# A change to a kernel

A Trainium2 kernel in raw Bass. Each change is traced through the code before it is run; then its result is given, and at the end why.

## The inputs

From the reference program:

~~~python
kernel_name = 'mk_adj_resnorm_d1_adj_r2_b730fe'
_drawn_inputs = setup_inputs
def setup_inputs(seed: int=0):
    np.random.seed(seed)
    _w = jnp.asarray
    def _rec_inputs():
        import jax
        import jax.numpy as jnp
        _gk = jax.random.key(seed)
        x = -0.001003 + 1 * jax.random.normal(jax.random.fold_in(_gk, 1), (8192, 128), jnp.float32)
        _w = (1.0 + jnp.arange(8192, dtype=jnp.float32)) ** (-0.5)
        _w = _w / _w.mean()
        _pij = jnp.clip(0.000488281 * _w[:, None] * _w[None, :], 0.0, 1.0)
        _a = jax.random.uniform(jax.random.fold_in(_gk, 2), (8192, 8192)) < _pij
        _af = _a.astype(jnp.float32)
        _af = _af * jax.random.uniform(jax.random.fold_in(_gk, 3), (8192, 8192), jnp.float32, 0.05, 0.999999)
        adj = _af
        return (x, adj)
    x, adj = _rec_inputs()
    def _L0_gnn_setup():
        import jax, jax.numpy as jnp
        import numpy as np
        N = 3072
        HID = 128
        T = 350
        DENSITY = 0.05
        key = jax.random.key(seed)
        k1, k2, k3, k4, k5, k6 = jax.random.split(key, 6)
        h = jax.random.normal(k1, (N, HID), dtype=jnp.float32)
        a = jax.random.uniform(k2, (N, N), dtype=jnp.float32)
        mask = jax.random.uniform(k3, (N, N)) < DENSITY
        adj = jnp.where(mask, a, 0.0)
        simlar = jax.random.normal(k4, (N, N), dtype=jnp.float32)
        s = 1.0 / np.sqrt(HID)
        W_proj = jax.random.uniform(k5, (HID, HID), minval=-s, maxval=s, dtype=jnp.float32)
        b_proj = jnp.zeros((HID,), dtype=jnp.float32)
        W_gcn = jax.random.uniform(k6, (HID, HID), minval=-s, maxval=s, dtype=jnp.float32)
        b_gcn = jnp.zeros((HID,), dtype=jnp.float32)
        return {'h': h, 'adj': adj, 'simlar': simlar, 'W_proj': W_proj, 'b_proj': b_proj, 'W_gcn': W_gcn, 'b_gcn': b_gcn}
    _L0_gnn_all = _L0_gnn_setup()
    _L0_gnn_in = {k: v for k, v in _L0_gnn_all.items() if k in ('W_proj', 'b_proj', 'W_gcn', 'b_gcn')}
    del _L0_gnn_all
    return {'x': x, 'adj': adj, 'L0_gnn_W_proj': _L0_gnn_in['W_proj'], 'L0_gnn_b_proj': _L0_gnn_in['b_proj'], 'L0_gnn_W_gcn': _L0_gnn_in['W_gcn'], 'L0_gnn_b_gcn': _L0_gnn_in['b_gcn']}
def setup_inputs(seed=0):
    import zlib
    import numpy as np
    out = dict(_drawn_inputs(seed))
    spreads = {'L0_gnn_b_proj': (0.0, 0.1), 'L0_gnn_b_gcn': (0.0, 0.1)}
    factors = {}
    for name, (base, spread) in spreads.items():
        noise = np.random.default_rng([zlib.crc32(name.encode()), seed]).standard_normal(out[name].shape)
        drawn = base * np.exp(spread * noise) if base else spread * noise
        out[name] = jnp.asarray(drawn.astype(out[name].dtype))
    for name, factor in factors.items():
        out[name] = (out[name] * factor).astype(out[name].dtype)
    return out
~~~

## The kernel

This version passes the check below.

~~~python
from contextlib import ExitStack
import concourse.bass as bass
import concourse.mybir as mybir
from concourse.alu_op_type import AluOpType as ALU
F32 = mybir.dt.float32
BF16 = mybir.dt.bfloat16
I32 = mybir.dt.int32
ACT = mybir.ActivationFunctionType
AX = mybir.AxisListType
TOP = 350
EPS = 1e-5
D = 128
GROUP = 512
TILES = GROUP // D
CHUNK = 1024
QUARTER = CHUNK // 4
WIDE = 2 * CHUNK
RUN = WIDE // 4
BLOCKS = CHUNK // D
STRIPS = GROUP // 32
FEW = STRIPS // TILES
HALF = GROUP // 2
A_RING = 3
T_RING = 4
SYNC_ROWS = 1
FOLD_ROWS = 4
FOLDS = 128 // FOLD_ROWS
PRE_BEHIND, G_BEHIND = 2, 7
LARGEST = 3.4028234663852886e38
FIRST_TANH = 17
G_EARLY = 13
LEAD = 2
WARM = 10
STEP_BITS = 30
def build(nc, x, adj, w_proj, b_proj, w_gcn, b_gcn, eye, same_row, same_fold, fold, out):
    N = x.shape[0]
    GROUPS = N // GROUP
    CHUNKS = N // CHUNK
    WIDES = N // WIDE
    ROW_TILES = N // D
    ALL = GROUPS * CHUNKS
    ALL_WIDE = GROUPS * WIDES
    LAST = ALL - CHUNKS
    RELU_AT, TURN_AT, FINISH_AT = CHUNKS // 4 + 1, CHUNKS // 2, 3 * CHUNKS // 4
    X_STEPS = N // GROUP
    COUNTS = (GROUPS - 1) * WIDES
    by_fold = [not (n % WIDES == WIDES - 1) for n in range(COUNTS)]
    fold_index = [by_fold[:n].count(True) for n in range(COUNTS + 1)]
    BY_ACT = 2 * (COUNTS - fold_index[COUNTS])
    PER_TWO = 2 * by_fold[:2 * WIDES].count(False)
    PAIRS = (GROUPS - 1) // 2
    assert BY_ACT > PAIRS * PER_TWO
    assert CHUNKS % 4 == 0 and GROUPS >= 4
    ctx = ExitStack()
    with ctx:
        def sb(name, shape, dt=F32):
            return ctx.enter_context(nc.sbuf_tensor(name, shape, dt))
        def sem(name):
            return ctx.enter_context(nc.semaphore(name))
        a_tiles = sb("a_tiles", [D, A_RING, STRIPS, RUN])
        t_tiles = sb("t_tiles", [D, T_RING, BLOCKS * GROUP])
        g_sb = sb("g_sb", [D, CHUNKS, BLOCKS, D])
        junk_sb = sb("junk", [D, (STRIPS - FEW) * QUARTER // 2])
        junk = junk_sb[:, :].bitcast(BF16).rearrange("p (i n) -> p i n", n=QUARTER)
        x_sb = sb("x_sb", [D, GROUP])
        feat = sb("feat", [D, GROUP])
        y_sb = sb("y_sb", [D, GROUP])
        o_sb = sb("o_sb", [D, GROUP])
        eye_sb = sb("eye_sb", [D, D])
        fold_sb = sb("fold_sb", [D, FOLDS])
        fold_bf = sb("fold_bf", [D, FOLDS], BF16)
        bp_sb = sb("bp_sb", [D, 1])
        bg_sb = sb("bg_sb", [D, 1])
        stats = sb("stats", [D, TILES, 6])
        mean = sb("mean", [D, TILES])
        diff = sb("diff", [D, TILES])
        m2 = sb("m2", [D, TILES])
        var_eps = sb("var_eps", [D, TILES])
        rstd = sb("rstd", [D, TILES])
        minus_half = sb("minus_half", [D, TILES])
        a_count = sb("a_count", [D, CHUNKS, 2])
        f_count = sb("f_count", [D, COUNTS])
        s_count = sb("s_count", [D, BY_ACT])
        bound = sb("bound", [D, 2 + GROUPS - 1 + PAIRS + 1])
        bound_max = sb("bound_max", [D, 3])
        bound_all = sb("bound_all", [1, 3])
        over_i = sb("over_i", [1, 1], I32)
        x_all = g_sb[:, :, :, :].rearrange("p (w u) b d -> p w (u b) d", u=2)
        wp_sb = junk_sb[:, 0:D]
        wg_sb = junk_sb[:, D:2 * D]
        x_t = (feat, y_sb, o_sb, x_sb)
        same_row_sb, same_fold_sb = t_tiles[:, 0, 0:D], t_tiles[:, 0, D:2 * D]
        h2_t = t_tiles[:, T_RING - 1, :].rearrange("p (s m q r) -> p s m q r", s=2, q=4, r=32)
        acc = ctx.enter_context(nc.psum_tensor("acc", [D, 2, GROUP], F32))
        work = ctx.enter_context(nc.psum_tensor("work", [D, 6, GROUP], F32))
        last_acc = (acc[:, (GROUPS - 1) % 2, 0:HALF], work[:, 5, 0:HALF])
        late_banks = (work[:, 4, :], acc[:, 1, :], work[:, 5, :], work[:, 3, :])
        def g_bank(m):
            return acc[:, m % 2, :] if m < X_STEPS - 4 else late_banks[m - X_STEPS + 4]
        warm_set = sem("warm_set")
        eye_loaded = sem("eye_loaded")
        proj_loaded = sem("proj_loaded")
        gcn_loaded = sem("gcn_loaded")
        consts_loaded = sem("consts_loaded")
        same_loaded = sem("same_loaded")
        x_first_loaded = [sem(f"x_first_loaded{q}") for q in range(4)]
        x_wide_loaded = [sem(f"x_wide_loaded{w}") for w in range(1, WIDES)]
        xt_ready = sem("xt_ready")
        xt_copied = sem("xt_copied")
        pre_ready = sem("pre_ready")
        h2_ready = sem("h2_ready")
        g_ready = sem("g_ready")
        g_copied = sem("g_copied")
        half_set = sem("half_set")
        a_half_loaded = [sem(f"a_half_loaded{s}") for s in range(A_RING)]
        a_loaded = [sem(f"a_loaded{s}") for s in range(A_RING)]
        x_loaded = sem("x_loaded")
        cut_ready = sem("cut_ready")
        squared_v = sem("squared_v")
        squared_s = sem("squared_s")
        turned = sem("turned")
        filtered = sem("filtered")
        used = sem("used")
        a_counted = sem("a_counted")
        folded = sem("folded")
        s_counted = sem("s_counted")
        counts_clear = sem("counts_clear")
        f_counted = sem("f_counted")
        fold_ready = sem("fold_ready")
        feat_ready = sem("feat_ready")
        feat_turned = sem("feat_turned")
        y_ready = sem("y_ready")
        stats_ready = sem("stats_ready")
        mv_ready = sem("mv_ready")
        norm_step = sem("norm_step")
        o_ready = sem("o_ready")
        o_stored = sem("o_stored")
        bound_mm = sem("bound_mm")
        bound_step = sem("bound_step")
        bound_turned = sem("bound_turned")
        flag_ready = sem("flag_ready")
        e_loaded = sem("e_loaded")
        e_squared = sem("e_squared")
        e_filtered = sem("e_filtered")
        e_step = sem("e_step")
        e_kept = sem("e_kept")
        e_turned = sem("e_turned")
        e_copied = sem("e_copied")
        e_acc = sem("e_acc")
        e_y = sem("e_y")
        e_mv = sem("e_mv")
        e_pool = sem("e_pool")
        e_out = sem("e_out")
        e_stored = sem("e_stored")
        block = ctx.enter_context(nc.Block())
        out_rows = out.rearrange("(g t p) d -> g p t d", p=D, t=TILES)
        x_rows = x.rearrange("(g t p) d -> g p t d", p=D, t=TILES)
        e_a, e_b = (a_tiles[:, n, :, :].rearrange("p s n -> p (s n)") for n in range(2))
        e_f = t_tiles[:, 0:2, :].rearrange("p s n -> p (s n)")[:, 0:N]
        def wait_slot(engine, n):
            done = n - A_RING + 1
            if done <= COUNTS and by_fold[done - 1]:
                engine.wait_ge(folded, fold_index[done])
            elif done <= COUNTS:
                engine.wait_ge(s_counted, 2 * (done - fold_index[done]))
            else:
                engine.wait_ge(a_counted, 4 * (done - COUNTS))
            engine.wait_ge(turned, 2 * done)
        def wait_landed(engine, n):
            later = n // A_RING
            engine.wait_ge(a_loaded[n % A_RING], 256 + 64 * (4 - SYNC_ROWS) * later)
            if later:
                engine.wait_ge(a_half_loaded[n % A_RING], 64 * SYNC_ROWS * later)
        def slot_pieces(n, rows):
            g, w = divmod(n, WIDES)
            strips = adj[(GROUPS - 1 - g) * GROUP:(GROUPS - g) * GROUP, :].rearrange("(i c) n -> c i n", c=32)
            return [(a_tiles[32 * q + j:32 * q + 32:4, n % A_RING, :, :],
                     strips[j::4, :, w * WIDE + q * RUN:w * WIDE + (q + 1) * RUN]) for j in rows for q in (0, 2, 1, 3)]
        def a_chunk(k):
            low = k % 2 * QUARTER
            return a_tiles[:, k // 2 % A_RING, :, low:low + QUARTER]
        on_vector = [k % 2 == 0 if k < LAST else k < ALL - 1 and k % 4 != 3 for k in range(ALL)]
        def squares_of_kind(k):
            return on_vector[:k + 1].count(on_vector[k])
        def wait_squared(engine, k):
            engine.wait_ge(squared_v if on_vector[k] else squared_s, squares_of_kind(k))
        EXACT_STEPS = 2 + 6 * STEP_BITS + 11
        search_i = sb("search_i", [D, 4], I32)
        thr_i, cand_i, bit_i, ok_i = (search_i[:, n:n + 1] for n in range(4))
        kept_count = sb("kept_count", [D, 2])
        cnt, need = kept_count[:, 0:1], kept_count[:, 1:2]
        def exact_rows(dve, V, moments):
            with dve.Fori(0, ROW_TILES) as t:
                base = t * EXACT_STEPS
                thr_f, cand_f = thr_i[:, :].bitcast(F32), cand_i[:, :].bitcast(F32)
                dve.wait_ge(e_loaded, 48 * t + 48)
                V.scalar_tensor_tensor(e_b, e_a, 0.0, e_a, ALU.max, ALU.mult).then_inc(e_squared, 1)
                dve.wait_ge(e_filtered, t + 1)
                V.memset(thr_i[:, :], 0).then_inc(e_step, 1)
                V.memset(bit_i[:, :], 1 << (STEP_BITS - 1)).then_inc(e_step, 1)
                with dve.Fori(0, STEP_BITS) as b:
                    at = base + 2 + 6 * b
                    dve.wait_ge(e_step, at)
                    V.tensor_tensor(cand_i[:, :], thr_i[:, :], bit_i[:, :], ALU.bitwise_or).then_inc(e_step, 1)
                    dve.wait_ge(e_step, at + 1)
                    V.tensor_scalar(e_f, e_a, cand_f, None, ALU.is_ge, ALU.add, accum_out=cnt[:, :]).then_inc(e_step, 1)
                    dve.wait_ge(e_step, at + 2)
                    V.tensor_scalar(ok_i[:, :], cnt[:, :], float(TOP), -1.0, ALU.is_ge, ALU.mult).then_inc(e_step, 1)
                    dve.wait_ge(e_step, at + 3)
                    V.tensor_tensor(ok_i[:, :], ok_i[:, :], bit_i[:, :], ALU.bitwise_and).then_inc(e_step, 1)
                    dve.wait_ge(e_step, at + 4)
                    V.tensor_tensor(thr_i[:, :], thr_i[:, :], ok_i[:, :], ALU.bitwise_or).then_inc(e_step, 1)
                    V.tensor_single_scalar(bit_i[:, :], bit_i[:, :], 1, ALU.logical_shift_right).then_inc(e_step, 1)
                at = base + 2 + 6 * STEP_BITS
                dve.wait_ge(e_step, at)
                V.tensor_scalar(e_f, e_a, thr_f, None, ALU.is_gt, ALU.add, accum_out=cnt[:, :]).then_inc(e_step, 1)
                dve.wait_ge(e_step, at + 1)
                V.tensor_scalar(need[:, :], cnt[:, :], -1.0, float(TOP), ALU.mult, ALU.add).then_inc(e_step, 1)
                V.tensor_scalar(e_f, e_a, thr_f, None, ALU.is_equal).then_inc(e_step, 1)
                dve.wait_ge(e_step, at + 3)
                V.tensor_tensor_scan(e_b, e_f, e_f, 0.0, ALU.add, ALU.max).then_inc(e_step, 1)
                dve.wait_ge(e_step, at + 4)
                V.scalar_tensor_tensor(e_f, e_b, need[:, :], e_f, ALU.is_le, ALU.mult).then_inc(e_step, 1)
                dve.wait_ge(e_step, at + 5)
                V.scalar_tensor_tensor(e_b, e_a, thr_f, e_f, ALU.is_gt, ALU.add).then_inc(e_step, 1)
                dve.wait_ge(e_step, at + 6)
                for c in range(CHUNKS):
                    w, u = divmod(c, 2)
                    to = e_f[:, c * CHUNK:(c + 1) * CHUNK].rearrange("p (b q r) -> p q b r", q=4, r=32)
                    kept, mask = (e[:, w * WIDE:(w + 1) * WIDE].rearrange("p (q u b r) -> p u q b r", q=4, u=2, r=32)[:, u]
                                  for e in (e_a, e_b))
                    ins = V.tensor_tensor(to, kept, mask, ALU.mult)
                ins.then_inc(e_kept, 1)
                for n in range(ROW_TILES // 4):
                    m = t * (ROW_TILES // 4) + n
                    dve.wait_ge(e_turned, m + 1)
                    if n == 0:
                        dve.wait_ge(e_kept, t + 1)
                    V.tensor_copy(e_b[:, n * GROUP:(n + 1) * GROUP], work[:, n % 2, :]).then_inc(e_copied, 1)
                dve.wait_ge(e_acc, t + 1)
                V.tensor_tensor(feat[:, 0:D], acc[:, 0, 0:D], x_sb[:, D:2 * D], ALU.add).then_inc(e_y, 1)
                dve.wait_ge(e_y, 2 * t + 1)
                V.scalar_tensor_tensor(y_sb[:, 0:D], feat[:, 0:D], 0.0, x_sb[:, 0:D], ALU.max, ALU.add)\
                    .then_inc(e_y, 1)
                dve.wait_ge(e_y, 2 * t + 2)
                V.bn_stats(stats[:, 0, :], y_sb[:, 0:D]).then_inc(e_step, 1)
                moments(e_step, at + 7, slice(0, 1), e_mv)
        @block.sync
        def _(sp):
            for q in range(4):
                at = q * GROUP
                sp.dma_start(x_all[:, 0, q * TILES:(q + 1) * TILES, :],
                             x[at:at + GROUP, :].rearrange("(p t) d -> p t d", t=TILES)).then_inc(x_first_loaded[q], 16)
            for w in range(1, WIDES):
                sp.dma_start(x_all[:, w, :, :].rearrange("p (a t) d -> p a (t d)", t=TILES),
                             x[w * WIDE:(w + 1) * WIDE, :].rearrange("(a p t) d -> p a (t d)", p=D, t=TILES))\
                    .then_inc(x_wide_loaded[w - 1], 16)
            for dst, src in ((bg_sb[:, :], b_gcn.rearrange("(d a) -> d a", a=1)), (fold_sb[:, :], fold)):
                sp.dma_start(dst, src).then_inc(consts_loaded, 16)
            sp.wait_ge(pre_ready, X_STEPS)
            def rows_in_and_out(g):
                if g >= 1:
                    sp.wait_ge(y_ready, g + 2)
                sp.dma_start(x_sb[:, :].rearrange("p (t d) -> p t d", t=TILES), x_rows[GROUPS - 1 - g])\
                    .then_inc(x_loaded, 16)
                if g >= 1:
                    sp.wait_ge(o_ready, g)
                    sp.dma_start(out_rows[GROUPS - g], o_sb[:, :].rearrange("p (t d) -> p t d", t=TILES))\
                        .then_inc(o_stored, 16)
            for n in range(A_RING, ALL_WIDE):
                wait_slot(sp, n)
                for dst, src in slot_pieces(n, range(4 - SYNC_ROWS, 4)):
                    sp.dma_start(dst, src).then_inc(a_half_loaded[n % A_RING], 16)
                g, w = divmod(n, WIDES)
                if w == WIDES // 2 and g >= 1:
                    rows_in_and_out(g - 1)
            sp.wait_ge(used, T_RING + ALL - 3)
            for dst, src in ((same_row_sb, same_row), (same_fold_sb, same_fold)):
                sp.dma_start(dst, src).then_inc(same_loaded, 16)
            rows_in_and_out(GROUPS - 1)
            for half in range(2):
                sp.wait_ge(o_ready, GROUPS + half)
                tiles = slice(2 * half, 2 * half + 2)
                sp.dma_start(out_rows[0, :, tiles, :], o_sb[:, half * HALF:(half + 1) * HALF]
                             .rearrange("p (t d) -> p t d", t=2)).then_inc(o_stored, 16)
            sp.wait_ge(flag_ready, 1)
            over = sp.value_load(over_i[0:1, 0:1])
            with sp.If(over > 0):
                adj_tiles = adj.rearrange("(t p) n -> t p n", p=D)
                x_tiles = x.rearrange("(t p) d -> t p d", p=D)
                with sp.Fori(0, ROW_TILES) as t:
                    sp.wait_ge(e_out, t + 1)
                    sp.dma_start(e_a, adj_tiles[bass.ds(t, 1)].rearrange("a p n -> (a p) n")).then_inc(e_loaded, 16)
                    sp.dma_start(x_sb[:, 0:D], x_tiles[bass.ds(t, 1)].rearrange("a p n -> (a p) n"))\
                        .then_inc(e_loaded, 16)
                    sp.dma_start(x_sb[:, D:2 * D], b_gcn.rearrange("(a d) -> a d", a=1).broadcast_to([D, D]))\
                        .then_inc(e_loaded, 16)
        @block.vector
        def _(dve):
            V = nc.vector
            def finish(g):
                dve.wait_ge(feat_turned, g + 2)
                dve.wait_ge(x_loaded, 16 * (g + 1))
                if g >= 1:
                    dve.wait_ge(o_ready, g)
                V.tensor_tensor(y_sb[:, :], acc[:, g % 2, :], x_sb[:, :], ALU.add).then_inc(y_ready, 1)
                dve.wait_ge(y_ready, g + 3)
                if g >= 1:
                    dve.wait_ge(mv_ready, g)
                for t in range(TILES):
                    V.bn_stats(stats[:, t, :], y_sb[:, t * D:(t + 1) * D]).then_inc(stats_ready, 1)
                moments(stats_ready, (TILES + 4) * g + TILES, slice(0, TILES), mv_ready)
            def moments(step, at, tiles, done):
                half = stats[:, tiles, :]
                dve.wait_ge(step, at)
                V.tensor_tensor(mean[:, tiles], half[:, :, 1], half[:, :, 4], ALU.add).then_inc(step, 1)
                V.tensor_tensor(diff[:, tiles], half[:, :, 1], half[:, :, 4], ALU.subtract).then_inc(step, 1)
                V.tensor_tensor(m2[:, tiles], half[:, :, 2], half[:, :, 5], ALU.add).then_inc(step, 1)
                dve.wait_ge(step, at + 3)
                V.tensor_scalar(mean[:, tiles], mean[:, tiles], 0.5, None, ALU.mult)
                V.scalar_tensor_tensor(diff[:, tiles], diff[:, tiles], 0.25, diff[:, tiles], ALU.mult, ALU.mult)
                V.tensor_scalar(m2[:, tiles], m2[:, tiles], 1.0 / D, EPS, ALU.mult, ALU.add).then_inc(step, 1)
                dve.wait_ge(step, at + 4)
                V.tensor_tensor(var_eps[:, tiles], m2[:, tiles], diff[:, tiles], ALU.add).then_inc(done, 1)
            def square(k):
                a = a_chunk(k)
                wait_landed(dve, k // 2)
                V.scalar_tensor_tensor(a, a, 0.0, a, ALU.max, ALU.mult).then_inc(squared_v, 1)
            def turn(k):
                wait_squared(dve, k)
                dve.wait_ge(used, k + 1)
                if k == T_RING - 1:
                    dve.wait_ge(g_ready, X_STEPS)
                V.transpose(t_tiles[:, k % T_RING, :].rearrange("p (b i r) -> p i b r", i=STRIPS, r=32),
                            a_chunk(k).rearrange("p i (b r) -> p i b r", r=32)).then_inc(turned, 1)
            V.memset(t_tiles[:, T_RING - 1, 0:GROUP // 2], 0.0).then_inc(warm_set, 1)
            V.memset(f_count[:, :], 0.0).then_inc(counts_clear, 1)
            dve.sem_inc(y_ready, 2)
            for k in range(ALL):
                g, c = divmod(k, CHUNKS)
                if on_vector[k]:
                    square(k)
                if k == 0:
                    turn(0)
                    dve.wait_ge(consts_loaded, 32)
                    V.tensor_copy(fold_bf[:, :], fold_sb[:, :]).then_inc(fold_ready, 1)
                elif k >= LAST:
                    turn(k - 1)
                elif k % 2 == 0:
                    turn(k - 1)
                    turn(k)
                if c == FINISH_AT and 1 <= g < GROUPS - 1:
                    finish(g - 1)
            turn(ALL - 1)
            finish(GROUPS - 2)
            STEPS = (TILES + 4) * (GROUPS - 1)
            def add_half(half):
                dve.wait_ge(feat_turned, GROUPS + 1 + half)
                cols = slice(half * HALF, (half + 1) * HALF)
                V.tensor_tensor(y_sb[:, cols], work[:, 2 + half, cols], x_sb[:, cols], ALU.add).then_inc(y_ready, 1)
                dve.wait_ge(y_ready, GROUPS + 2 + half)
                for t in range(2 * half, 2 * half + 2):
                    V.bn_stats(stats[:, t, :], y_sb[:, t * D:(t + 1) * D]).then_inc(stats_ready, 1)
                moments(stats_ready, STEPS + 6 * half + 2, slice(2 * half, 2 * half + 2), mv_ready)
            def scale_half(half):
                dve.wait_ge(norm_step, 2 * GROUPS - 1 + half)
                for t in range(2 * half, 2 * half + 2):
                    ins = V.tensor_scalar(o_sb[:, t * D:(t + 1) * D], y_sb[:, t * D:(t + 1) * D], mean[:, t:t + 1],
                                          rstd[:, t:t + 1], ALU.subtract, ALU.mult)
                ins.then_inc(o_ready, 1)
            dve.wait_ge(x_loaded, 16 * GROUPS)
            dve.wait_ge(o_ready, GROUPS - 1)
            dve.wait_ge(mv_ready, GROUPS - 1)
            dve.wait_ge(bound_mm, 3)
            V.tensor_reduce(bound[:, 0:2], work[:, 4, 0:CHUNKS * 2].rearrange("p (c t) -> p t c", t=2),
                            AX.X, ALU.add).then_inc(bound_step, 1)
            V.tensor_reduce(bound[:, 2:GROUPS + 1], work[:, 4, D:D + COUNTS].rearrange("p (g c) -> p g c", c=WIDES),
                            AX.X, ALU.add).then_inc(bound_step, 1)
            paired = 2 * D + PAIRS * PER_TWO
            V.tensor_reduce(bound[:, GROUPS + 1:GROUPS + 1 + PAIRS], work[:, 4, 2 * D:paired]
                            .rearrange("p (g c) -> p g c", c=PER_TWO), AX.X, ALU.add).then_inc(bound_step, 1)
            V.tensor_reduce(bound[:, GROUPS + 1 + PAIRS:], work[:, 4, paired:2 * D + BY_ACT], AX.X, ALU.add)                .then_inc(bound_step, 1)
            dve.wait_ge(bound_step, 4)
            for t, cols in enumerate((slice(0, 2), slice(2, GROUPS + 1), slice(GROUPS + 1, GROUPS + 2 + PAIRS))):
                V.tensor_reduce(bound_max[:, t:t + 1], bound[:, cols], AX.X, ALU.max).then_inc(bound_step, 1)
            add_half(0)
            dve.wait_ge(bound_turned, 3)
            V.tensor_reduce(bound_all[:, :], work[0:1, 0, 0:3 * D].rearrange("p (t d) -> p t d", t=3), AX.X, ALU.max)\
                .then_inc(bound_step, 1)
            dve.wait_ge(bound_step, 8)
            V.tensor_tensor(bound_all[:, 1:2], bound_all[:, 1:2], bound_all[:, 2:3], ALU.add).then_inc(bound_step, 1)
            dve.wait_ge(bound_step, 9)
            V.tensor_tensor(bound_all[:, 0:1], bound_all[:, 0:1], bound_all[:, 1:2], ALU.max).then_inc(bound_step, 1)
            dve.wait_ge(bound_step, 10)
            V.tensor_scalar(over_i[:, :], bound_all[:, 0:1], TOP + 0.5, None, ALU.is_gt).then_inc(flag_ready, 1)
            add_half(1)
            dve.wait_ge(o_stored, 16 * (GROUPS - 1))
            scale_half(0)
            scale_half(1)
            dve.wait_ge(flag_ready, 1)
            over = dve.value_load(over_i[0:1, 0:1])
            with dve.If(over > 0):
                dve.wait_ge(o_ready, GROUPS + 1)
                exact_rows(dve, V, moments)
        @block.scalar
        def _(act):
            S = nc.scalar
            act.dma_start(eye_sb[:, :], eye).then_inc(eye_loaded, 16)
            act.dma_start(wp_sb[:, :], w_proj).then_inc(proj_loaded, 16)
            act.dma_start(bp_sb[:, :], b_proj.rearrange("(d a) -> d a", a=1)).then_inc(proj_loaded, 16)
            act.dma_start(wg_sb[:, :], w_gcn).then_inc(gcn_loaded, 16)
            act.sem_inc(f_counted, 4)
            def square(k):
                act.wait_ge(cut_ready, squares_of_kind(k))
                S.activation(a_chunk(k), a_chunk(k), ACT.Square).then_inc(squared_s, 1)
            def count_last_group(k):
                c = k - LAST
                wait_squared(act, k)
                for part, strips in enumerate((slice(0, FEW), slice(FEW, STRIPS))):
                    if c + part >= 1:
                        act.wait_ge(a_counted, 2 * c + part)
                    S.activation(junk[:, 0:strips.stop - strips.start, :], a_chunk(k)[:, strips, :], ACT.Sign,
                                 accum_out=a_count[:, c, part:part + 1]).then_inc(a_counted, 1)
            def count_turned(k):
                g, part = k // CHUNKS, k % 2
                act.wait_ge(turned, k + 1)
                S.activation(a_chunk(k), a_chunk(k), ACT.Sign, accum_out=s_count[:, 2 * g + part:2 * g + part + 1])\
                    .then_inc(s_counted, 1)
            def count_folded(n):
                act.wait_ge(folded, fold_index[n] + 1)
                sums = work[:, fold_index[n] % 4, :]
                S.activation(sums, sums, ACT.Sign, accum_out=f_count[:, n:n + 1]).then_inc(f_counted, 1)
            def filter(k):
                act.wait_ge(turned, k + 1)
                t = t_tiles[:, k % T_RING, :]
                S.activation(t, t, ACT.Tanh).then_inc(filtered, 1)
            def relu(g):
                act.wait_ge(used, T_RING + CHUNKS * (g + 1))
                act.wait_ge(feat_turned, g + 1)
                S.activation(feat[:, :], acc[:, g % 2, :], ACT.Relu, bias=bg_sb[:, :]).then_inc(feat_ready, 1)
            g_flat = g_sb[:, :, :, :].rearrange("p c b d -> p (c b d)")
            def copy_g(m):
                act.wait_ge(g_ready, m + 1)
                S.activation(g_flat[:, m * GROUP:(m + 1) * GROUP], g_bank(m), ACT.Copy).then_inc(g_copied, 1)
            for s in range(G_EARLY + G_BEHIND):
                if s < X_STEPS:
                    act.wait_ge(xt_ready, s + 1)
                    if s >= 4:
                        act.wait_ge(pre_ready, s - 3)
                    S.activation(x_t[s % 4][:, :].rearrange("d (p t) -> d p t", t=TILES),
                                 work[:, s % 3, :].rearrange("d (t p) -> d p t", t=TILES), ACT.Copy).then_inc(xt_copied, 1)
                m = s - PRE_BEHIND
                if 0 <= m < X_STEPS:
                    w, q = divmod(m, 4)
                    if m == 0:
                        act.wait_ge(proj_loaded, 32)
                    act.wait_ge(pre_ready, m + 1)
                    if w >= 2:
                        act.wait_ge(g_ready, 4 * (w - 1))
                    S.activation(h2_t[:, w % 2, :, q, :], work[:, 3 + m % 3, :].rearrange("p (m r) -> p m r", r=32),
                                 ACT.Tanh, bias=bp_sb[:, :]).then_inc(h2_ready, 1)
                if s >= G_BEHIND:
                    copy_g(s - G_BEHIND)
                if s == FIRST_TANH:
                    filter(0)
            square(1)
            for m in range(G_EARLY, X_STEPS):
                copy_g(m)
            act.wait_ge(consts_loaded, 32)
            act.wait_ge(counts_clear, 1)
            for k in range(ALL):
                g, c = divmod(k, CHUNKS)
                if LAST <= k:
                    if not on_vector[k]:
                        square(k)
                    if k < ALL - 1:
                        count_last_group(k)
                    if k == LAST + 1 and not by_fold[COUNTS - 1]:
                        count_turned(LAST - 1)
                    filter(k - 1)
                elif k % 2 == 1 and k >= 3:
                    filter(k - 2)
                    if not by_fold[k // 2 - 1]:
                        count_turned(k - 2)
                    square(k)
                    filter(k - 1)
                    if not by_fold[k // 2]:
                        count_turned(k - 1)
                if k % 2 == 1 and 3 <= k <= LAST + 1 and by_fold[(k - 3) // 2]:
                    count_folded((k - 3) // 2)
                if c == RELU_AT and g >= 1:
                    relu(g - 1)
            filter(ALL - 1)
            count_last_group(ALL - 1)
            act.wait_ge(feat_turned, GROUPS)
            for half in range(2):
                act.wait_ge(used, T_RING + ALL + half)
                cols = slice(half * HALF, (half + 1) * HALF)
                S.activation(feat[:, cols], last_acc[half], ACT.Relu, bias=bg_sb[:, :])\
                    .then_inc(feat_ready, 1)
            act.wait_ge(flag_ready, 1)
            over = act.value_load(over_i[0:1, 0:1])
            out_tiles = out.rearrange("(t p) d -> t p d", p=D)
            with act.If(over > 0):
                act.wait_ge(o_stored, 16 * (GROUPS + 1))
                with act.Fori(0, ROW_TILES) as t:
                    act.wait_ge(e_squared, t + 1)
                    S.activation(e_a, e_b, ACT.Tanh).then_inc(e_filtered, 1)
                    act.wait_ge(e_out, t + 2)
                    act.dma_start(out_tiles[bass.ds(t, 1)].rearrange("a p n -> (a p) n"), o_sb[:, 0:D])\
                        .then_inc(e_stored, 16)
                    act.wait_ge(e_stored, 16 * t + 16)
            act.wait_ge(o_stored, 16 * (GROUPS + 1))
        @block.tensor
        def _(pe):
            T = nc.tensor
            pe.sem_inc(used, T_RING)
            pe.sem_inc(feat_turned, 1)
            pe.wait_ge(warm_set, 1)
            clear = t_tiles[:, T_RING - 1, 0:GROUP // 2].bitcast(BF16)
            for n in range(WARM):
                T.matmul(work[:, 5, :], clear[:, 0:D], clear, start=True, stop=True)
            pe.wait_ge(eye_loaded, 16)
            def make_g(m):
                w, n = divmod(m, 4)
                pe.wait_ge(h2_ready, 4 * w + 4)
                if m == 0:
                    pe.wait_ge(gcn_loaded, 16)
                if 2 <= m < X_STEPS - 4:
                    pe.wait_ge(g_copied, m - 1)
                elif m == X_STEPS - 3:
                    pe.wait_ge(g_copied, m - 1)
                for b in range(TILES):
                    rows = h2_t[:, w % 2, n * TILES + b, :, :].rearrange("p q r -> p (q r)")
                    ins = T.matmul(g_bank(m)[:, b * D:(b + 1) * D], rows, wg_sb[:, :], start=True, stop=True)
                ins.then_inc(g_ready, 1)
            for s in range(G_EARLY + G_BEHIND):
                if s < X_STEPS:
                    w, q = divmod(s, 4)
                    if w == 0:
                        pe.wait_ge(x_first_loaded[q], 16)
                    elif q == 0:
                        pe.wait_ge(x_wide_loaded[w - 1], 16)
                    if s >= 3:
                        pe.wait_ge(xt_copied, s - 2)
                    for t in range(TILES):
                        ins = T.transpose(work[:, s % 3, t * D:(t + 1) * D], x_all[:, w, q * TILES + t, :], eye_sb[:, :])
                    ins.then_inc(xt_ready, 1)
                m = s - PRE_BEHIND
                if 0 <= m < X_STEPS:
                    if m == 0:
                        pe.wait_ge(proj_loaded, 32)
                    pe.wait_ge(xt_copied, m + 1)
                    if m >= 3:
                        pe.wait_ge(h2_ready, m - 2)
                    T.matmul(work[:, 3 + m % 3, :], wp_sb[:, :], x_t[m % 4][:, :], start=True, stop=True)\
                        .then_inc(pre_ready, 1)
                if s >= G_BEHIND:
                    make_g(s - G_BEHIND)
            def fold_slot(n):
                wait_squared(pe, 2 * n)
                wait_squared(pe, 2 * n + 1)
                pe.wait_ge(f_counted, fold_index[n] + 1)
                upper = a_tiles[:, n % A_RING, :, :].bitcast(BF16).rearrange("p i (n two) -> p i n two", two=2)
                for i in range(STRIPS):
                    w = i % 4
                    ins = T.matmul(work[32 * w:32 * w + 32, fold_index[n] % 4, :], fold_bf[:, :], upper[:, i, :, 1],
                                   start=(i < 4), stop=(i >= STRIPS - 4))
                ins.then_inc(folded, 1)
            def multiply(k):
                g, c = divmod(k, CHUNKS)
                if c == 0 and g >= 1:
                    pe.wait_ge(y_ready, g + 1)
                pe.wait_ge(filtered, k + 1)
                if k == 0:
                    pe.wait_ge(g_copied, X_STEPS - 5)
                elif k < CHUNKS:
                    pe.wait_ge(g_copied, max(X_STEPS - 5, 2 * c + 2))
                for b in range(BLOCKS):
                    ins = T.matmul(acc[:, g % 2, :], g_sb[:, c, b, :], t_tiles[:, k % T_RING, b * GROUP:(b + 1) * GROUP],
                                   start=(c == 0 and b == 0), stop=(c == CHUNKS - 1 and b == BLOCKS - 1))
                ins.then_inc(used, 1)
            def multiply_half(k, half, low, high):
                c = k % CHUNKS
                pe.wait_ge(filtered, k + 1)
                for b in range(low, high):
                    at = b * GROUP + half * HALF
                    ins = T.matmul(last_acc[half], g_sb[:, c, b, :], t_tiles[:, k % T_RING, at:at + HALF],
                                   start=(c == 0 and b == 0), stop=(c == CHUNKS - 1 and b == BLOCKS - 1))
                if high == BLOCKS:
                    ins.then_inc(used, 1)
            def multiply_last_group(k):
                c = k % CHUNKS
                if c == 0:
                    pe.wait_ge(y_ready, GROUPS)
                pe.wait_ge(filtered, k + 1)
                for b in range(BLOCKS):
                    for half in range(2):
                        at = b * GROUP + half * HALF
                        ins = T.matmul(last_acc[half], g_sb[:, c, b, :], t_tiles[:, k % T_RING, at:at + HALF],
                                       start=(c == 0 and b == 0), stop=False)
                ins.then_inc(used, 1)
            def turn_back_half(half):
                pe.wait_ge(feat_ready, GROUPS + half)
                for t in range(2 * half, 2 * half + 2):
                    ins = T.transpose(work[:, 2 + half, t * D:(t + 1) * D], feat[:, t * D:(t + 1) * D], eye_sb[:, :])
                ins.then_inc(feat_turned, 1)
            def turn_back(g):
                pe.wait_ge(feat_ready, g + 1)
                for t in range(TILES):
                    ins = T.transpose(acc[:, g % 2, t * D:(t + 1) * D], feat[:, t * D:(t + 1) * D], eye_sb[:, :])
                ins.then_inc(feat_turned, 1)
            multiply(0)
            pe.wait_ge(fold_ready, 1)
            fold_slot(0)
            for m in range(G_EARLY, X_STEPS):
                make_g(m)
            for k in range(ALL):
                g, c = divmod(k, CHUNKS)
                if k % 2 == 1 and 1 < k < LAST and by_fold[k // 2]:
                    fold_slot(k // 2)
                if 2 <= k < CHUNKS:
                    multiply(k - 1)
                elif CHUNKS < k < LAST + LEAD:
                    multiply(k - LEAD)
                elif k > CHUNKS:
                    multiply_last_group(k - LEAD)
                if c == TURN_AT and g >= 1:
                    turn_back(g - 1)
            for k in range(ALL - LEAD, ALL - 1):
                multiply_last_group(k)
            multiply_half(ALL - 1, 0, 0, BLOCKS)
            pe.wait_ge(f_counted, 4 + fold_index[COUNTS])
            pe.wait_ge(s_counted, 2 * (COUNTS - fold_index[COUNTS]))
            pe.wait_ge(a_counted, 2 * CHUNKS)
            pe.wait_ge(same_loaded, 32)
            T.matmul(work[:, 4, 0:CHUNKS * 2], same_row_sb, a_count[:, :, :].rearrange("p c t -> p (c t)"),
                     start=True, stop=True).then_inc(bound_mm, 1)
            T.matmul(work[:, 4, D:D + COUNTS], same_fold_sb, f_count[:, :], start=True, stop=True).then_inc(bound_mm, 1)
            T.matmul(work[:, 4, 2 * D:2 * D + BY_ACT], same_row_sb, s_count[:, :], start=True, stop=True)\
                .then_inc(bound_mm, 1)
            multiply_half(ALL - 1, 1, 0, BLOCKS // 2)
            turn_back_half(0)
            pe.wait_ge(bound_step, 7)
            for t in range(3):
                T.transpose(work[0:1, 0, t * D:(t + 1) * D], bound_max[:, t:t + 1], eye_sb[:, :]).then_inc(bound_turned, 1)
            multiply_half(ALL - 1, 1, BLOCKS // 2, BLOCKS)
            turn_back_half(1)
            pe.wait_ge(flag_ready, 1)
            over = pe.value_load(over_i[0:1, 0:1])
            with pe.If(over > 0):
                with pe.Fori(0, ROW_TILES) as t:
                    pe.wait_ge(e_kept, t + 1)
                    for n in range(ROW_TILES // 4):
                        if n >= 2:
                            pe.wait_ge(e_copied, t * (ROW_TILES // 4) + n - 1)
                        for w in range(4):
                            m = 4 * n + w
                            ins = T.transpose(work[:, n % 2, w * D:(w + 1) * D], e_f[:, m * D:(m + 1) * D], eye_sb[:, :])
                        ins.then_inc(e_turned, 1)
                    pe.wait_ge(e_copied, (t + 1) * (ROW_TILES // 4))
                    for n in range(ROW_TILES):
                        c, b = divmod(n, BLOCKS)
                        ins = T.matmul(acc[:, 0, 0:D], e_b[:, n * D:(n + 1) * D], g_sb[:, c, b, :],
                                       start=(n == 0), stop=(n == ROW_TILES - 1))
                    ins.then_inc(e_acc, 1)
        @block.gpsimd
        def _(pool):
            G = nc.gpsimd
            G.memset(minus_half[:, :], -0.5).then_inc(half_set, 1)
            pool.wait_ge(half_set, 1)
            def normalise(g):
                y = y_sb[:, :].rearrange("p (t d) -> p t d", t=TILES)
                o = o_sb[:, :].rearrange("p (t d) -> p t d", t=TILES)
                if g >= 1:
                    pool.wait_ge(o_ready, g)
                    pool.wait_ge(o_stored, 16 * g)
                pool.wait_ge(mv_ready, g + 1)
                G.tensor_tensor(o, y, mean[:, :].unsqueeze(2).broadcast_to([D, TILES, D]), ALU.subtract)\
                    .then_inc(norm_step, 1)
                G.tensor_tensor(rstd[:, :], var_eps[:, :], minus_half[:, :], ALU.pow).then_inc(norm_step, 1)
                pool.wait_ge(norm_step, 2 * g + 2)
                G.tensor_tensor(o, o, rstd[:, :].unsqueeze(2).broadcast_to([D, TILES, D]), ALU.mult).then_inc(o_ready, 1)
            def cut(k):
                a = a_chunk(k)
                wait_landed(pool, k // 2)
                wait_squared(pool, k - 1)
                G.tensor_scalar(a, a, LARGEST, 0.0, ALU.min, ALU.max).then_inc(cut_ready, 1)
            for n in range(ALL_WIDE):
                if n == 0:
                    pool.wait_ge(x_first_loaded[3], 16)
                elif n == A_RING:
                    cut(1)
                if n >= A_RING:
                    if not on_vector[2 * n - 3]:
                        cut(2 * n - 3)
                    wait_slot(pool, n)
                for dst, src in slot_pieces(n, range(4) if n < A_RING else range(4 - SYNC_ROWS)):
                    pool.dma_start(dst, src).then_inc(a_loaded[n % A_RING], 16)
                g, w = divmod(n, WIDES)
                if w == 1 and g >= 2:
                    normalise(g - 2)
            cut(ALL - 1)
            normalise(GROUPS - 2)
            pool.wait_ge(o_ready, GROUPS - 1)
            for half in range(2):
                tiles = slice(2 * half, 2 * half + 2)
                pool.wait_ge(mv_ready, GROUPS + half)
                G.tensor_tensor(rstd[:, tiles], var_eps[:, tiles], minus_half[:, tiles], ALU.pow).then_inc(norm_step, 1)
            pool.wait_ge(flag_ready, 1)
            over = pool.value_load(over_i[0:1, 0:1])
            with pool.If(over > 0):
                pool.wait_ge(o_stored, 16 * (GROUPS + 1))
                pool.sem_inc(e_out, 1)
                with pool.Fori(0, ROW_TILES) as t:
                    pool.wait_ge(e_mv, t + 1)
                    G.tensor_tensor(o_sb[:, 0:D], y_sb[:, 0:D], mean[:, 0:1].broadcast_to([D, D]),
                                    ALU.subtract).then_inc(e_pool, 1)
                    G.tensor_tensor(rstd[:, 0:1], var_eps[:, 0:1], minus_half[:, 0:1], ALU.pow).then_inc(e_pool, 1)
                    pool.wait_ge(e_pool, 2 * t + 2)
                    G.tensor_tensor(o_sb[:, 0:D], o_sb[:, 0:D], rstd[:, 0:1].broadcast_to([D, D]), ALU.mult)\
                        .then_inc(e_out, 1)
_INS = ["x", "adj", "L0_gnn_W_proj", "L0_gnn_b_proj", "L0_gnn_W_gcn", "L0_gnn_b_gcn"]
def kernel(**inputs):
    import numpy as np
    import concourse.bacc as bacc
    from concourse.bass_utils import run_bass_kernel_spmd
    nc = bacc.Bacc("TRN2", target_bir_lowering=False, num_devices=1)
    row = np.arange(D)
    arrays = {f"in_{name}": np.ascontiguousarray(inputs[name]) for name in _INS}
    arrays["in_eye"] = np.eye(D, dtype=np.float32)
    arrays["in_same_row"] = (row[:, None] % 32 == row[None, :] % 32).astype(np.float32)
    folded = 32 // FOLD_ROWS
    arrays["in_same_fold"] = ((row[:, None] // 32 == row[None, :] // 32)
                              & (row[:, None] % folded == row[None, :] % folded)).astype(np.float32)
    arrays["in_fold"] = (row[:, None] // FOLD_ROWS == row[None, :FOLDS]).astype(np.float32)
    args = [nc.dram_tensor(name, a.shape, mybir.dt.from_np(a.dtype), kind="ExternalInput").ap() for name, a in arrays.items()]
    out = nc.dram_tensor("out_dram", arrays["in_x"].shape, F32, kind="ExternalOutput").ap()
    build(nc, *args, out)
    return run_bass_kernel_spmd(nc, [arrays], core_ids=[0]).results[0]["out_dram"]
~~~

## The check

Each version is built for the chip and then run in the instruction-level simulator with its race detector on. The run must end, and the outputs must be finite and agree with the reference within bounds. A version can fail by a data race, a semaphore race, a deadlock, NaN or inf, wrong values, a read of memory that it has not written, or a refusal by the build. The simulator fills memory that was never written with NaN and refuses most reads of bytes that still belong to an earlier tile.

## Change 1, to the kernel above

~~~diff
--- before.py
+++ after.py
@@ -44,7 +44,7 @@
     RELU_AT, TURN_AT, FINISH_AT = CHUNKS // 4 + 1, CHUNKS // 2, 3 * CHUNKS // 4
     X_STEPS = N // GROUP
     COUNTS = (GROUPS - 1) * WIDES
-    by_fold = [not (n % WIDES == WIDES - 1) for n in range(COUNTS)]
+    by_fold = [not (n % 8 in (2, 5, 7)) for n in range(COUNTS)]
     fold_index = [by_fold[:n].count(True) for n in range(COUNTS + 1)]
     BY_ACT = 2 * (COUNTS - fold_index[COUNTS])
     PER_TWO = 2 * by_fold[:2 * WIDES].count(False)
~~~

### Trace

1. The one hunk changes `by_fold` from "false where `n % 4 == 3`" to "false where `n % 8` is 2, 5 or 7". It feeds `fold_index`, `BY_ACT`, `PER_TWO`, the width of `s_count`, the work banks of `fold_slot`, the waits on `folded`, `s_counted` and `f_counted`, and the columns of the last bound matmul.

2. Constants: N = 8192, GROUPS = 16, CHUNKS = 8, WIDES = 4, ALL = 128, LAST = 120, COUNTS = 60. Before, 15 slots were false: BY_ACT = 30 and PER_TWO = 4. Now seven full eights give 21, and n = 58 (58 % 8 = 2) makes 22. So BY_ACT = 44, PER_TWO = 6, PAIRS = 7 and folds = 38. `assert BY_ACT > PAIRS * PER_TWO` reads 44 > 42 and holds.

3. Can the slot waits still be met? For n = 5, done = 3, slot 2 is false, and the wait is `s_counted` >= 2*(3-2) = 2. `count_turned(4)` runs at k = 5 and `count_turned(5)` at k = 7, the latter ahead of `square(7)`. For n = 8, done = 6 and the wait is 2*(6-4) = 4, met by `count_turned(11)` at k = 13. The pool queue does `cut(13)` before that wait, so no cycle forms.

4. Tail: slot 59 (59 % 8 = 3) is now folded. `fold_slot(59)` runs at k = 119, under `1 < k < LAST`. `count_folded(59)` runs at k = 121, allowed by `k <= LAST + 1`, and `count_turned(119)` is skipped. For n = 62 the wait is `folded` >= 38, the total. PE's last waits are `f_counted` >= 42 = 4 + 38 and `s_counted` >= 44 = 2*22. All are reachable, so deadlock closes.

5. Fold banks: slots 0, 1, 3, 4 take work banks 0 to 3. Bank 3 was last `g_bank(15)`, read by `copy_g(15)`. `fold_slot(4)` at k = 9 passes `wait_squared(pe, 9)`, and `square(9)` follows `copy_g(15)` on the scalar queue, which the Trainium skill's PSUM page calls strict FIFO. Bank reuse thereafter waits `f_counted`. This closes.

6. Where do the 22 scalar counts go? `s_count[:, 2 * g + part:2 * g + part + 1]` with `g, part = k // CHUNKS, k % 2`. The index is by group, with room for one scalar-counted slot per group. Group 0 has slot 2: k = 4, 5 write columns 0, 1. Group 1 has slots 5 and 7: k = 10, 11 write columns 2, 3, then k = 14, 15 write columns 2, 3 again. Group 14 has slot 58: k = 116, 117 write columns 28, 29. So columns 0 to 29 are written, and the even-slot counts of odd groups lose slot 5, 13 and so on.

7. Is the second write to columns 2, 3 a race? `square(13)` follows both first counts in the scalar queue. `turn(13)` waits for it through `wait_squared`, and `filter(13)` waits `turned` >= 14 ahead of `count_turned(14)`. The two writes are ordered, so this is a lost count and not a race.

8. Who writes columns 30 to 43? The tensor is `s_count = sb("s_count", [D, BY_ACT])`, now 44 wide. The only initialising memset of a count is `V.memset(f_count[:, :], 0.0)`; nothing clears `s_count`, and the only writer is `count_turned`, whose largest column is 2*14+1 = 29. Fourteen columns on all 128 partitions are never written.

9. The reader: `T.matmul(work[:, 4, 2 * D:2 * D + BY_ACT], same_row_sb, s_count[:, :], ...)` takes all 44 as the moving operand, after `pe.wait_ge(s_counted, 44)`. That wait counts increments, not columns, so it passes while columns 30 to 43 still hold the fill. This runs unconditionally, on every input. The output range 256 to 300 fits bank 4's 512.

10. Downstream: `paired` = 256 + 42 = 298. The paired reduce covers columns 0 to 41 and the last one 42, 43, so groups 5, 6 and the tail sum include NaN. `bound_max` and `over_i` then rest on it. Even with those bytes zero, the pairing of columns to groups would be wrong, six columns now spanning three groups.

11. Weighing: slot waits, fold banks and rewrites all close. The certain fault is the matmul's read of `s_count` columns 30 to 43, sized by the new BY_ACT but addressed by group. It comes near the end of the run on every schedule, ahead of any output comparison. The forecast is a read of never-written memory; the same fault may show as NaN on the way.

Verdict before the run: it reads memory that it has not written, or goes out of bounds (chance of passing: 3 in 100).

### Result

The version read memory that it had not written, or went out of bounds.

~~~text
RuntimeError: Attempt to read data for sbuf tensor s_count (id: 28) accessed memory that's partially uninitialized
~~~

## Trying a fix

Steps 6, 8 and 9 found this: the message's partially uninitialized `s_count` is its columns 30 to 43. A repair must give each of the 22 scalar-counted slots its own column pair, in slot order; clearing the tensor would leave step 6's lost counts.

~~~diff
--- before.py
+++ after.py
@@ -423,5 +423,5 @@
                                  accum_out=a_count[:, c, part:part + 1]).then_inc(a_counted, 1)
             def count_turned(k):
-                g, part = k // CHUNKS, k % 2
+                g, part = k // 2 - fold_index[k // 2], k % 2
                 act.wait_ge(turned, k + 1)
                 S.activation(a_chunk(k), a_chunk(k), ACT.Sign, accum_out=s_count[:, 2 * g + part:2 * g + part + 1])\
~~~

The ordinal of a scalar-counted slot runs 0 to 21, so columns 0 to 43 are each written once before `s_counted` reaches 44. Each pair of groups owns six consecutive columns, as `PER_TWO` expects, and group 14 owns 42 and 43. The remaining risk is a race or deadlock behind that matmul, which the read had hidden, or a bound raised past 350; the code there keeps its waits and the adjacency is sparse, which makes both unlikely. Chance of passing: 92 in 100.

The patched version passed the check.

The run confirms that distinct columns remove the unwritten read and that the new slot pattern ends without a race in the simulator; the patched version was not run on a chip. It does not by itself show the pairing of columns to groups, since either value of `over_i` may give matching outputs. The patch cures the fault, adds no wait and keeps the new `by_fold`. `g` in `count_turned` now holds a slot's ordinal.

## Why change 1 failed

A buffer sized by a count needs a writer index that follows the same count. `BY_ACT` follows the number of slots left to `count_turned`, while the index followed the group. The passing kernel had exactly one such slot in each of groups 0 to 14, so the two agreed.

By the code a chip can be harmed too (not run): leftover bytes and lost counts feed `over_i`, which chooses the exact path.

The trace in hindsight. Steps 6, 8 and 9 decided it, and the cause is the real one. One clause of step 6 is false: "the even-slot counts of odd groups lose slot 5, 13"; those slots are odd-numbered, and both parts of each are overwritten, for example k = 10 and 11 by 14 and 15. The recounts of 38 folds and `f_counted` 42 hold. The pass of the patched version, which keeps the new `by_fold`, supports the closings of steps 3 to 5 in the simulator. The mispaired columns of step 10 and the rewrites of step 7 are absent from it, since each scalar-counted part then has its own column.

To carry over. When a change alters how many items take a path whose results go to a buffer sized by that count, recompute each writer's index for all items and compare the columns written with the columns read. A semaphore that counts increments does not show that the columns are distinct.
